# A change to a kernel

A Trainium2 kernel in raw Bass. Each change is traced through the code before it is run; then its result is given, and at the end why.

## The inputs

From the reference program:

~~~python
kernel_name = 'mk_prb_d1_jaxref_r8_32df17'
~~~

The reference program's inputs, by name, type and shape:

~~~text
L0_attn_x: float32 [8, 1024, 128]
L0_attn_W_off: float32 [128, 64]
L0_attn_b_off: float32 [64]
L0_attn_W_attn: float32 [128, 32]
L0_attn_b_attn: float32 [32]
L0_attn_W_out: float32 [128, 128]
L0_attn_b_out: float32 [128]
L0_ffn_router_w: float32 [8, 128]
L0_ffn_expert_bias: float32 [8]
L0_ffn_w1: float32 [8, 256, 128]
L0_ffn_w3: float32 [8, 256, 128]
L0_ffn_w2: float32 [8, 128, 256]
L0_ffn_sw1: float32 [2, 256, 128]
L0_ffn_sw3: float32 [2, 256, 128]
L0_ffn_sw2: float32 [2, 128, 256]
~~~

## The kernel

This version passes the check below. Parts that the changes do not touch are left out, as marked.

~~~python
from contextlib import ExitStack
import numpy as np
import concourse.bass as bass
from concourse import mybir
ALU = mybir.AluOpType
ACT = mybir.ActivationFunctionType
AX = mybir.AxisListType
F32 = mybir.dt.float32
F16 = mybir.dt.float16
I32 = mybir.dt.int32
I16 = mybir.dt.int16
U32 = mybir.dt.uint32
P = 128
BATCH, SEQ = 8, 1024
TOK = BATCH * SEQ
NT = TOK // P
BLK = 512
TPB = BLK // P
NB = TOK // BLK
TPS = SEQ // P
HEADS, POINTS = 8, 4
HP = HEADS * POINTS
E, NSH, HID = 8, 2, 256
NE = E + NSH
CHOICES = 2
PROJ = 2 * HP + E
# ... lines 27 to 29 left out
PAIRS = [(u, v) for u, lo, hi in RUNS for v in range(lo, hi)]
NPAIR = len(PAIRS)
# ... lines 32 to 35 left out
TILES = NT
# ... lines 37 to 39 left out
SLOTS = TILES * P
ROWW = 137
# ... lines 42 to 48 left out
WORDS = -(-TILES // PER_WORD)
# ... lines 50 to 55 left out
W1, W3, W2 = 0, HID, 2 * HID
WCOL = 3 * HID
UNITS = TOK // BLK * NSH * 2
ROUND = 8
PARTS = [(0, 2), (2, 5), (5, 10), (10, 16)]
PART_OF = [k for k, (lo, hi) in enumerate(PARTS) for _ in range(lo, hi)]
ROOT_AT = {1: 1, 2: 4, 3: 9}
PROJ_LAG = 5
CSUM_BLOCK = 8
ATT = 4
# ... lines 66 to 80 stand in the diff
EXTRA_FROM = 8
class Job:
    def __init__(self, t=None, i=None):
        self.t, self.i = t, i
        self.main = t is not None
# ... lines 86 to 98 left out
    job.place = q
# ... lines 100 to 140 left out
def pipeline(eng, total, unroll, peel, parts, begin=lambda g: None):
# ... lines 142 to 146 left out
        for lag, part in parts:
# ... lines 148 to 155 left out
    for s in range(unroll * full, total + last):
        if s % unroll == 0:
            begin(s // unroll)
        for lag, part in parts:
            if s - lag < total:
                part((s - lag) // unroll, (s - lag) % unroll)
def straight(lo, hi, parts):
    for s in range(lo, hi):
# ... lines 164 to 174 stand in the diff
            return ctx.enter_context(nc.sbuf_tensor(name, shape, dt))
        def sem(name):
            return ctx.enter_context(nc.semaphore(name))
        pAB = ctx.enter_context(nc.psum_tensor("pAB", [P, 4, 512], F32))
        pA, pB = pAB[:, 0:2, :], pAB[:, 2:4, :]
        pY = ctx.enter_context(nc.psum_tensor("pY", [P, 2, 512], F32))
        pV = ctx.enter_context(nc.psum_tensor("pV", [P, 2, 512], F32))
        base = sb("base", [P, NT, P], F32)
        rows = sb("rows", [P, NT, ROWW], I32)
        xT = sb("xT", [P, NB, TPB, 2, P], F16)
        wsp = sb("wsp", [P, 2, NE, WCOL], F16)
        whi, wlo = wsp[:, 0], wsp[:, 1]
        wraw = sb("wraw", [P, 2, W2], F32)
        proj = sb("proj", [P, NT, PROJ], F32)
        wp_raw = sb("wp_raw", [P, PROJ], F32)
        wp = sb("wp", [P, 2, PROJ], F16)
# ... lines 191 to 196 stand in the diff
        units = sb("units", [P, 6, 512], F32)
        silu = units[:, 0:2, :]
        xs = units[:, 0:4, :].rearrange("p r (j c) -> p r j c", j=TPB)
        hotT = units[:, 2:6, :].bitcast(F16)
        hbuf = sb("hbuf", [P, 4, 512], F32)
        second = wsp[:, :, :, W2:WCOL].bitcast(F32)
# ... lines 203 to 213 left out
        rt = early[:, 14 * NT:26 * NT].rearrange("p (k t) -> p k t", t=NT)
# ... lines 215 to 217 left out
        scratch_a = free_lo[:, 0:NT * HP]
        scratch_b = free_hi[:, 0:NT * HP]
        member = free_lo[:, 0:256].bitcast(F16).rearrange("p (e t) -> p e t", e=E)
        paired = free_lo[:, 256:1152].bitcast(F16).rearrange("p (g t) -> p g t", g=NPAIR)
        scan = free_lo[:, 1152:2944].rearrange("p (g t) -> p g t", g=NPAIR)
        place = free_hi[:, 0:NPAIR * NT].rearrange("p (g t) -> p g t", g=NPAIR)
        seg = sb("seg", [P, 3, NPAIR], F32)
        seg16 = sb("seg16", [P, 2, NPAIR], F16)
# ... lines 226 to 228 left out
        slot = sb("slot", [P, NT], I32)
# ... lines 230 to 236 left out
        tab_scr = aw_row[:, 2 * NT * HEADS:2 * NT * HEADS + (2 + 2 * E) * NPAIR].rearrange("p (m g) -> p m g", g=NPAIR)
        count = aw_row[:, 15 * P:16 * P]
        aw = rows[:].bitcast(F32).rearrange("p t w -> p (t w)")[:, AW_AT:AW_AT + AW_WORDS].rearrange(
            "p (s t g b h) -> p s t g b h", s=2, t=TPS, g=NG, b=HI16)
        parts = aw_row[:, 0:4 * BLK].rearrange("p (r t c) -> p r t c", r=4, t=2)
        unread = small[:].rearrange("p r c -> p (r c)").bitcast(F16).rearrange("p (r c) -> p r c", r=4)
        wmax = aw_row[:, 0:2 * NT * HEADS].rearrange("p (k t h) -> p k t h", k=2, h=HEADS)
# ... lines 244 to 250 stand in the diff
        proj_i16 = proj[:].bitcast(I16)
        ilo, ihi = proj_i16[:, :, 0:HP], proj_i16[:, :, HP:2 * HP]
        table = sb("table", [P, BATCH, 2, HI16 * GRP], F16)
        attn_all = sb("attn_all", [P, NT], F32)
        row_words = rows[:].rearrange("p t w -> p (t w)")
        xr_flat = row_words[:, 0:TILES * CW].bitcast(F16)
        xrT = xr_flat.rearrange("p (r s k c) -> p r s k c", r=MAIN_STEPS, s=2, k=2)
        meta = row_words[:, TILES * CW:TILES * ROWW].rearrange("p (t m) -> p t m", m=META)
# ... lines 259 to 280 left out
        w2_ready = sem("w2_ready")
# ... lines 282 to 294 left out
        row_in = [sem(f"row_in{r}") for r in range(4)]
# ... lines 296 to 298 left out
        scratch_free = sem("scratch_free")
# ... lines 300 to 308 left out
        seg_kept = sem("seg_kept")
        extras_ready = sem("extras_ready")
        spread_ready = sem("spread_ready")
        sides_done = sem("sides_done")
        sides_ready = sem("sides_ready")
        side_parts = sem("side_parts")
        share_ready = sem("share_ready")
# ... lines 316 to 322 stand in the diff
        clipped = sem("clipped")
        size_ready = sem("size_ready")
        logit_exp = sem("logit_exp")
        tsel_ready = sem("tsel_ready")
        first_done = sem("first_done")
        table_done = sem("table_done")
        table_ready = sem("table_ready")
# ... lines 330 to 335 stand in the diff
        l2 = sem("l2")
        y_read = sem("y_read")
        hot_ready = sem("hot_ready")
        aw_ready = sem("aw_ready")
        hot_turned = [sem(f"hot_turned{r}") for r in range(TURNS)]
# ... lines 341 to 364 left out
        def rows_landed(eng, step):
            n = TURN_ORDER.index(step)
            before = sum(2 if s < MAIN_STEPS else min(2, EXTRAS - 2 * (s - MAIN_STEPS)) for s in TURN_ORDER[n % AHEAD:n + 1:AHEAD])
            eng.wait_ge(d_in[n % AHEAD], 16 * before)
        block = ctx.enter_context(nc.Block())
        @block.sync
        def _(sp):
            for q in range(NQ):
                sp.dma_start(base_blk[:, NB // NQ * q:NB // NQ * (q + 1), :],
                             x_blk[NB // NQ * q:NB // NQ * (q + 1)].rearrange("i p w -> p i w")).then_inc(x_in[q], 16)
                if q == NQ // 2 - 1:
                    for r in range(2):
                        sp.dma_start(wraw[:, r, 0:W2], wall[r, :, 0:W2]).then_inc(w_in[r], 16)
            for dst, src in [(wo[:], w_out), (bo_raw[:], b_out.broadcast_to([P, P]))] + [(c[k][:], const[k]) for k in const if k != "ident"]:
                sp.dma_start(dst, src).then_inc(const_in, 16)
            for r in range(2):
                sp.dma_start(second[:, :, r, :], wall[r, :, W2:WCOL].rearrange("p (h c) -> p h c", h=2)).then_inc(w2_ready, 16)
            for i in range(NB):
                r = i % 4
                sp.wait_ge(rows_lo, i + 1)
                sp.dma_start(xT[:, i].rearrange("p j s c -> p (j s) c"), stage[:, r].rearrange("p j s c -> p (j s c)"),
# ... lines 386 to 399 stand in the diff
                if m >= TURNS:
                    sp.wait_ge(v_done, m + 1 - TURNS)
                sp.dma_start(hotT[:, m % TURNS].rearrange("p (k c) -> p k c", c=P),
                             hot[:, m // 4 % 2, 2 * (m % 4):2 * (m % 4) + 2].rearrange("p s g b h -> p (s g b h)"),
                             transpose=True).then_inc(hot_turned[m % TURNS], 16)
                if m % 4 == 3 and 2 * NSH + m // 4 < NE:
                    e = 2 * NSH + m // 4
                    sp.wait_ge(w_split, e - 1)
                    load_first(e)
            def write_block(i):
                sp.wait_ge(attn_added, i + 1)
                sp.dma_start(out_blk[i], base_blk[:, i, :]).then_inc(out_done, 16)
            def load_extra(a, landed):
                with sp.register(f"extra{a}") as tile:
# ... lines 414 to 420 stand in the diff
                    sp.wait_ge(d_l1, LAST_OF_TURN[n - AHEAD] + 1)
                if step < MAIN_STEPS:
                    sp.dma_start(meta[:, 2 * step:2 * step + 2], sorted_steps[step][:, :, CW:ROWW]).then_inc(d_in[n % AHEAD], 16)
                    sp.dma_start(xrT[:, step].rearrange("p s k c -> p s (k c)"), sorted_halves[step][:, 0:2 * P],
                                 transpose=True).then_inc(d_in[n % AHEAD], 16)
                else:
                    if step == MAIN_STEPS:
                        sp.wait_ge(hot_ready, BATCH)
                        sp.wait_ge(aw_ready, BATCH)
                        sp.wait_ge(extras_ready, 1)
# ... lines 431 to 435 left out
            sp.wait_ge(out_done, 16 * NB)
        @block.tensor
        def _(pe):
            def project(g, r):
# ... lines 440 to 443 left out
                for j in range(TPB):
                    for m, (s, w) in enumerate(((0, 0), (0, 1), (1, 0), (1, 1))):
                        mm = pe.matmul(pV[:, r % 2, j * PROJ:(j + 1) * PROJ],
                                       xT[:, i, j, s, :],
                                       wp[:, w, :], start=(m == 0), stop=(m == 3))
                mm.then_inc(proj_done, 1)
# ... lines 450 to 454 left out
            def routing_products(g, u):
                n = ROUND * g + u
                if n == SEG_UNIT:
                    pe.wait_ge(seg_ready, 1)
                    pe.matmul(pV[:, 0, 0:NPAIR], c["before"][:], seg16[:, 1, :], start=True, stop=False)
                    pe.matmul(pV[:, 0, 0:NPAIR], c["ones"][:], seg16[:, 0, :], start=False, stop=True)
                    pe.matmul(pV[:, 0, 32:32 + NPAIR], c["ones"][:], seg16[:, 0, :], start=True, stop=True)
                    pe.matmul(pV[:, 1, 32:32 + NPAIR], c["ones"][:], seg16[:, 0, :], start=True, stop=True)
                    pe.matmul(pV[0:NPAIR, 1, P:2 * P], seg16[:, 1, :], c["ones"][:], start=True, stop=True).then_inc(seg_done, 1)
                if n == TAB_UNIT:
                    pe.wait_ge(tab_ready, 1)
                    for k in range(2):
                        pe.matmul(pV[0:1, 0, (k + 2) * P:(k + 2) * P + 2 * WORDS], tab16[:, k:k + 1],
# ... lines 468 to 474 stand in the diff
                    for k in range(2):
                        mm = pe.matmul(pV[:, k, :], c["low_sel"][:],
                                       tsel[:, 8 * k:8 * k + 8, :].rearrange("p b c -> p (b c)"), start=True, stop=True)
                    mm.then_inc(table_done, 1)
            def first_products(b, u):
                n, x, h = 8 * b + u, (u // 2) % 2, u % 2
                if past(n, 2):
                    pe.wait_ge(hf_done, n - 1)
                xi = lambda s: xT[:, bass.ds(2 * b + u // 4, 1), :, s, :].rearrange("p o j c -> p (o j) c")
                for bank, col in ((pA, W1), (pB, W3)):
# ... lines 485 to 488 left out
                    mm = pe.matmul(out4, wlo[:, x, w], xi(0), start=False, stop=True)
                mm.then_inc(l1, 1)
            def second_products(b, u):
# ... lines 492 to 494 left out
                pe.wait_ge(hf_done, n + 1)
# ... lines 496 to 498 left out
                for j in range(TPB):
                    o, t = pY[:, u // 4, j * P:(j + 1) * P], slice(j * P, (j + 1) * P)
                    mm = pe.matmul(o, hbuf[:, u % 4, t], second[:, h, x, :], start=False,
                                   stop=(u % 4 == 3), skip_group_check=True)
                mm.then_inc(l2, 1)
            def pick(g, u):
                m = ROUND * (g - ATT) + u
                pe.wait_ge(hot_turned[u % TURNS], 16 * (2 * (g - ATT) + u // TURNS + 1))
                if past(m, 2):
                    pe.wait_ge(v_read, m - 1)
                for k in range(2 * NG):
                    for s in range(2):
                        mm = pe.matmul(pV[:, u % 2, k * 64:(k + 1) * 64], hotT[:, u % TURNS, k * P:(k + 1) * P],
                                       table[:, bass.ds(2 * (g - ATT) + u // 4, 1), s, :].rearrange("p o c -> p (o c)"),
                                       start=(s == 0), stop=(s == 1))
                mm.then_inc(v_done, 1)
            pe.wait_ge(w_split, NSH)
            pe.wait_ge(w2_ready, 16 * NSH)
            pe.wait_ge(small_split, 2)
            pe.wait_ge(share_set, 1)
            shared = [(0, first_products, 0, UNITS), (3, second_products, 0, UNITS)]
# ... lines 520 to 529 stand in the diff
            def load_experts(t):
                if t % (PER_WORD * PER_LOAD) == 0:
                    at = t // PER_WORD
                    _, now = nc.values_load_multi_w_load_instructions(
                        words[0:1, 0, at:min(at + PER_LOAD, WORDS)], engines=(mybir.EngineType.PE,), min_val=0,
                        max_val=2 ** (2 * FIELD * PER_WORD) - 1,
# ... lines 536 to 560 left out
            def spread_sides():
                pe.wait_ge(spread_ready, 1)
                pe.wait_ge(v_read, APAIRS)
                for b in range(2):
                    mm = pe.matmul(pV[:, b, :], c["ones"][:], spread.rearrange("p t m -> p (t m)")[:, b * BLK:(b + 1) * BLK],
                                   start=True, stop=True)
                mm.then_inc(sides_done, 1)
            def r_turn(g, r):
# ... lines 569 to 576 left out
                for k in range(job.experts):
                    for s in range(2):
                        mm = pe.transpose(pT16[:, job.i % 2, k, s, :], xe16[:, 2 * job.i + k, s * P:(s + 1) * P], c["ident"][:])
                mm.then_inc(d_turn, 1)
            def r_first(g, r):
                q = UNROLL * g + r
                job = JOBS[q]
                if q == 0:
                    pe.wait_ge(w_split, NE)
# ... lines 586 to 591 left out
                else:
                    pe.wait_ge(hf_done, UNITS)
                for bank, col, done in ((2 * (q % 2), W1, d_a), (2 * (q % 2) + 1, W3, d_l1)):
                    for k in range(job.experts):
                        x = lambda s: xrT[:, job.step, s, job.t % 2, :] if job.main else xeT[:, job.i % RING, k, s, :]
                        for h in range(2):
                            o = pAB[:, bank, (2 * k + h) * P:(2 * k + h + 1) * P]
                            if job.main:
                                hi, lo = (first_weight(job.t, k, s, col + h * P) for s in range(2))
                            else:
                                e = NSH + COMER[2 * job.i + k + 1]
                                hi, lo = (wsp[:, s, e, col + h * P:col + (h + 1) * P] for s in range(2))
                            pe.matmul(o, hi, x(0), start=True, stop=False)
                            pe.matmul(o, hi, x(1), start=False, stop=False)
                            mm = pe.matmul(o, lo, x(0), start=False, stop=True)
# ... lines 607 to 611 left out
            def r_second(g, r):
# ... lines 613 to 619 left out
                else:
                    pe.wait_ge(y_read, NB)
                for k in range(job.experts):
                    o = pY[:, q % 2, k * P:(k + 1) * P]
                    for h in range(2):
# ... lines 625 to 629 left out
                        mm = pe.matmul(o, hbuf[:, q % 4, c0:c0 + P], w, start=(h == 0), stop=(h == 1))
# ... lines 631 to 634 left out
                mm.then_inc(d_l2, 1)
# ... lines 636 to 646 left out
        def _(act):
            for dst, src in [(wp_raw[:], wproj), (c["ident"][:], const["ident"]), (bp[:], bproj)]:
                act.dma_start(dst, src).then_inc(first_in, 16)
            def split_high(g, r):
                act.wait_ge(w_in[r], 16 * (g + 1))
                nc.scalar.activation(whi[:, bass.ds(2 * g + r, 1), 0:W2].rearrange("p o c -> p (o c)"),
                                     wraw[:, r, 0:W2], ACT.Copy, scale=WS).then_inc(w_split_hi, 1)
            def root(k):
                part = slice(TPB * PARTS[k][0], TPB * PARTS[k][1])
                act.wait_ge(var_ready, k + 1)
                nc.scalar.activation(st[:, 5, part], st[:, 4, part], ACT.Sqrt).then_inc(root_ready, 1)
# ... lines 658 to 674 left out
            def shared_high(g, r):
                i = 4 * g + r
                if i == CSUM_BLOCK:
                    act.wait_ge(const_in, 16 * n_const)
                    nc.scalar.copy(bo[:], bo_raw[:]).then_inc(wp_hi, 1)
# ... lines 680 to 682 left out
            def exponentials(g, u):
                n = ROUND * g + u
                if n == SEG_UNIT + 1:
                    act.wait_ge(seg_done, 1)
                    nc.scalar.copy(count[0:NPAIR, :], pV[0:NPAIR, 1, P:2 * P]).then_inc(count_ready, 1)
                if n == TAB_UNIT + 1:
                    act.wait_ge(tab_done, 1)
                    nc.scalar.copy(seg_keep[:], pV[:, 1, 32:96].rearrange("p (k g) -> p k g", k=2)[:, :, 0:NPAIR]).then_inc(seg_kept, 1)
                if n == GAP_UNIT:
                    act.wait_ge(gap_ready, 1)
                    nc.scalar.activation(rt[:, 5, :], rt[:, 4, :], ACT.Exp).then_inc(gap_exp, 1)
                if n == LOGIT_UNIT:
# ... lines 695 to 700 stand in the diff
                    act.wait_ge(first_done, 1)
# ... lines 702 to 712 stand in the diff
                act.wait_ge(l1, n + 1)
                if past(n, 2):
                    act.wait_ge(hf_done, n - 1)
                nc.scalar.activation(silu[:, u % 2, :], pA[:, u % 2, :], ACT.Silu,
                                     scale=1 / (XS * WS)).then_inc(silu_done, 1)
            def sums(g, u):
                m = ROUND * (g - ATT) + u
# ... lines 720 to 726 left out
            def clear_rows(g, u):
                if u % 2:
                    i = 4 * (g - ATT) + u // 2
                    nc.scalar.activation(yt[:, bass.ds(TPB * i, TPB)], c["ident"][:].unsqueeze(1).broadcast_to([P, TPB, P]),
                                         ACT.Copy, scale=0.0).then_inc(y_cleared, 1)
            def routed_high(g, u):
                if u % 4 == 1:
                    split_high(g - (ATT - 1), u // 4)
            shared = [(0, silu_unit, 0, UNITS)]
            routing = shared[:1] + [(0, exponentials, 0, UNITS)] + shared[1:]
# ... lines 737 to 746 stand in the diff
                if job.main:
                    return
                act.wait_ge(d_turn, job.i + 1)
                if job.i == 0:
                    act.wait_ge(v_done, APAIRS)
                if job.i >= RING:
                    act.wait_ge(d_l1, [j.place for j in JOBS if j.i == job.i - RING][0] + 1)
                nc.scalar.copy(xeT[:, job.i % RING, 0:job.experts], pT16[:, job.i % 2, 0:job.experts]).then_inc(d_xt, 1)
            def r_silu(g, r):
# ... lines 756 to 760 left out
                else:
                    act.wait_ge(hf_done, UNITS)
                    act.wait_ge(l2, UNITS)
                nc.scalar.activation(silu[:, q % 2, 0:job.cols], pAB[:, 2 * (q % 2), 0:job.cols], ACT.Silu,
                                     scale=1 / (XS * WS)).then_inc(d_silu, 1)
                if q == 1:
                    act.wait_ge(sides_done, 1)
                    nc.scalar.copy(sides.rearrange("p t k e -> p (t k e)"), pV[:].rearrange("p b c -> p (b c)")).then_inc(sides_ready, 1)
            pipeline(act, NJOB, UNROLL, NJOB // UNROLL, [(0, r_xt), (2, r_silu)])
        @block.gpsimd
        def _(pool):
            nc.gpsimd.memset(share[:], 2.0 / P).then_inc(share_set, 1)
            def rows_low(g, r):
# ... lines 774 to 776 left out
                nc.gpsimd.tensor_tensor(stage[:, r, :, 1, :], xs[:, r, :, :], stage[:, r, :, 0, :], ALU.subtract).then_inc(rows_lo, 1)
            pipeline(pool, NB, 4, 1, [(0, rows_low)])
            pool.wait_ge(const_in, 16 * n_const)
            nc.gpsimd.tensor_copy(rows[:, :, DEST], c["dest"][:]).then_inc(meta_init, 1)
            pool.wait_ge(cw_pair, 1)
            for m, (choice, k) in enumerate(((5, 8), (4, 9))):
                nc.gpsimd.tensor_tensor(r8[:, choice], r8[:, choice], rt[:, k, :].unsqueeze(2).broadcast_to([P, NT, E]),
                                        ALU.mult).then_inc(cw_part, 1)
            pool.wait_ge(cw_part, 2)
            nc.gpsimd.tensor_tensor(rows32[:, :, CW:CW + E], r8[:, 5], r8[:, 4], ALU.add).then_inc(cw_ready, 1)
            for r in range(4):
                pool.wait_ge(row_in[r], 16 * (NB // 4))
            pool.wait_ge(slot_ready, 1)
            pool.wait_ge(cw_ready, 1)
            pool.wait_ge(meta_init, 1)
            for n, t in enumerate(SORT_ORDER):
                if n < AW_ROWS:
                    pool.wait_ge(hf_done, PACE_FROM + n * (AW_UNIT - PACE_FROM) // AW_ROWS)
# ... lines 795 to 801 stand in the diff
                if t >= OUT_SEMS:
                    pool.wait_ge(d_out[t % OUT_SEMS], 16 * (t // OUT_SEMS))
                pool.sem_inc(pool_go, 1)
                pool.indirect_dma_start(out_rows, bass.IndirectOffsetOnAxis(ap=meta[:, t, DEST - CW:DEST - CW + 1].bitcast(U32), axis=0),
                                        yt[:, t], None, bounds_check=TOK - 1, oob_is_err=False,
                                        compute_op=ALU.add).then_inc(d_out[t % OUT_SEMS], 16)
            pool.wait_ge(out_done, 16 * NB)
# ... lines 809 to 814 left out
        def _(dve):
            v = nc.vector
            steps = [0]
            def then(ins):
                steps[0] += 1
                ins.then_inc(dv, 1)
                dve.wait_ge(dv, steps[0])
            def split_low(g, r):
                row = lambda a: a[:, bass.ds(2 * g + r, 1), 0:W2].rearrange("p o c -> p (o c)")
                dve.wait_ge(w_split_hi, 2 * g + r + 1)
                v.scalar_tensor_tensor(row(wlo), wraw[:, r, 0:W2], WS, row(whi), ALU.mult, ALU.subtract).then_inc(w_split, 1)
            def block_statistics(i):
                if i % (NB // NQ) == 0:
                    dve.wait_ge(x_in[i // (NB // NQ)], 16)
                for t in range(TPB * i, TPB * (i + 1)):
                    ins = v.bn_stats(stats[:, t, :], base[:, t, :])
                ins.then_inc(stats_done, 1)
            def variances(k):
                part = slice(TPB * PARTS[k][0], TPB * PARTS[k][1])
# ... lines 834 to 840 left out
                v.tensor_scalar(st[:, 4, part], st[:, 2, part], 1.0 / P / (2 * XS) ** 2, EPS / (2 * XS) ** 2,
                                ALU.mult, ALU.add).then_inc(var_ready, 1)
            def scales(part):
                row = lambda k: st[:, k, TPB * PARTS[part][0]:TPB * PARTS[part][1]]
                dve.wait_ge(root_ready, part + 1)
# ... lines 846 to 849 left out
                v.scalar_tensor_tensor(row(1), row(0), -0.5, row(7), ALU.mult, ALU.mult).then_inc(scaled, 1)
# ... lines 851 to 856 left out
            v.scalar_tensor_tensor(wp[:, 1, :], wp_raw[:], WS, wp[:, 0, :], ALU.mult, ALU.subtract).then_inc(small_split, 1)
# ... lines 858 to 860 left out
            def later_parts(g, r):
# ... lines 862 to 874 left out
                if i == NB - 1:
# ... lines 876 to 878 left out
                    v.tensor_tensor(bo[P // 2:P, :], bo_raw[P // 2:P, :], bo[P // 2:P, :], ALU.subtract).then_inc(small_split, 1)
            def rows_high(g, r):
                i = 4 * g + r
                dve.wait_ge(xs_ready, i + 1)
                if g:
                    dve.wait_ge(xt_in[r], 16 * g)
                    dve.wait_ge(row_in[r], 16 * g)
                v.tensor_copy(stage[:, r, :, 0, :], xs[:, r, :, :]).then_inc(rows_hi, 1)
            def read_projections(g, r):
                i = 4 * g + r
                dve.wait_ge(proj_done, i + 1)
                v.scalar_tensor_tensor(proj[:, bass.ds(TPB * i, TPB), :],
                                       pV[:, r % 2, 0:TPB * PROJ].rearrange("p (j c) -> p j c", c=PROJ), 1 / (XS * WS),
                                       bp[:].unsqueeze(1).broadcast_to([P, TPB, PROJ]),
                                       ALU.mult, ALU.add).then_inc(proj_read, 1)
# ... lines 894 to 898 left out
            def hf_unit(b, u):
# ... lines 900 to 903 left out
                v.scalar_tensor_tensor(hbuf[:, u % 4, :], pB[:, u % 2, :], 1 / (XS * WS), silu[:, u % 2, :],
                                       ALU.mult, ALU.mult).then_inc(hf_done, 1)
            def add_shared(b, u):
# ... lines 907 to 911 left out
                v.scalar_tensor_tensor(row, pY[:, u // 4, :], 1.0, row, ALU.mult, ALU.add).then_inc(y_read, 1)
            shared_parts = [(0, hf_unit, 0, UNITS), (4, add_shared, 0, UNITS)]
            unit = [0]
            def shared_unit():
                straight(unit[0], unit[0] + 1, shared_parts)
                unit[0] += 1
            dve.wait_ge(proj_read, NB)
# ... lines 919 to 932 left out
            v.tensor_tensor(rt[:, 4, :], rt[:, 2, :], rt[:, 0, :], ALU.subtract).then_inc(gap_ready, 1)
            shared_unit()
            v.tensor_tensor(r8[:, 4], r8[:, 1], wide8(rt[:, 3, :]), ALU.is_equal).then_inc(choice_ready, 1)
# ... lines 936 to 940 left out
            for u, lo, hi in RUNS:
                n = hi - lo
                ins = v.tensor_tensor(paired[:, first_pair:first_pair + n], member[:, lo:hi],
# ... lines 944 to 946 left out
            flat = paired.rearrange("p g t -> p (g t)")
            v.memset(seg16[:, 0, 0:1], 0.0)
            then(v.tensor_tensor_scan(scan.rearrange("p g t -> p (g t)"), flat, flat, 0.0, ALU.add, ALU.max))
            then(v.tensor_copy(seg16[:, 0, 1:NPAIR], scan[:, 0:NPAIR - 1, NT - 1]))
            v.tensor_tensor(seg16[:, 1, :], scan[:, :, NT - 1], seg16[:, 0, :], ALU.subtract).then_inc(seg_ready, 1)
            shared_unit()
            dve.wait_ge(gap_exp, 1)
            then(v.tensor_scalar(rt[:, 6, :], rt[:, 5, :], 1.0, None, ALU.add))
# ... lines 955 to 977 stand in the diff
            part = lambda k, h: pV[0:1, 0, (k + 2) * P + h * WORDS:(k + 2) * P + (h + 1) * WORDS]
            for h in range(2):
                v.tensor_scalar(words[:, h, :], part(1, h), float(2 ** FIELD), None, ALU.mult)
                then(v.tensor_copy(words[:, 2 + h, :], part(0, h)))
            for h in range(2):
# ... lines 983 to 996 stand in the diff
            same = c["same_gather"][:].unsqueeze(1).broadcast_to([P, 8, HI16 * GRP])
            for k in range(2):
                ins = v.tensor_tensor(table[:, 4 * k:4 * k + 4].rearrange("p b s c -> p (b s) c"),
# ... lines 1000 to 1014 stand in the diff
            then(v.scalar_tensor_tensor(fl[0], whole, 0.0, size, ALU.add, ALU.is_gt))
            shared_unit()
            then(v.tensor_tensor(fl[1], whole, fl[0], ALU.subtract))
            shared_unit()
            then(v.tensor_tensor(idx3, fl[1], signs, ALU.mult))
            shared_unit()
            then(v.tensor_scalar(ilo, idx3, LO16 - 1, None, ALU.bitwise_and))
            then(v.tensor_scalar(ihi, idx3, 4, HI16 - 1, ALU.logical_shift_right, ALU.bitwise_and))
            v.memset(seg[:, 0, 0:1], 0.0).then_inc(scratch_free, 1)
            shared_unit()
            def one_hot(g, u):
                batch = 2 * (g - ATT) + (u // 4 + 1)
                if u % 4 == 0 and past(batch, 2):
                    for r in range(TURNS):
                        dve.wait_ge(hot_turned[r], 16 * (batch - 1))
                src = proj_i16[:, bass.ds(TPS * batch, TPS), 0:HP].rearrange("p t (g h) -> p t g h", h=GRP)
                for k in range(LO16 // 4 * (u % 4), LO16 // 4 * (u % 4 + 1)):
                    ins = v.tensor_scalar(hot[:, (u // 4 + 1) % 2, :, :, k, :], src, float(k), None, ALU.is_equal)
                if u % 4 == 3:
                    ins.then_inc(hot_ready, 1)
            def weighted_high(g, u):
                batch, quarter = 2 * (g - ATT) + (u + 2) // 4, (u + 2) % 4
# ... lines 1037 to 1044 stand in the diff
                for k in range(HI16 // 4 * quarter, HI16 // 4 * (quarter + 1)):
                    ins = v.scalar_tensor_tensor(aw[:, (u + 2) // 4 % 2, :, :, k, :], src, float(k), w, ALU.is_equal, ALU.mult)
                if quarter == 3:
                    ins.then_inc(aw_ready, 1)
            def weigh(g, u):
                m = ROUND * (g - ATT) + u
                if past(m, 2):
                    dve.wait_ge(attn_saved, m - 1)
                if u % 4 == 0:
                    dve.wait_ge(aw_ready, 2 * (g - ATT) + (u // 4 + 1))
                dve.wait_ge(v_done, m + 1)
                v.tensor_tensor(parts[:, u % 2].rearrange("p t c -> p (t c)"), pV[:, u % 2, :],
                                aw[:, u // 4, 2 * (u % 4):2 * (u % 4) + 2].rearrange("p t g a h -> p (t g a h)"),
                                ALU.mult).then_inc(v_read, 1)
# ... lines 1059 to 1069 left out
            def extra_table():
                f = lambda k: seg[:, k, :]
                dve.wait_ge(seg_kept, 1)
# ... lines 1073 to 1078 left out
                v.scalar_tensor_tensor(active[:], f(0), 0.0, f(1), ALU.is_gt, ALU.mult).then_inc(extras_ready, 1)
            def spread_out(g, u):
                if ROUND * g + u == SPREAD_UNIT:
                    for r in range(TURNS):
                        dve.wait_ge(hot_turned[r], 16 * (BATCH - 1))
                    v.tensor_tensor(spread, c["ident"][:, 0:TILES].unsqueeze(2).broadcast_to([P, TILES, 2 * E]),
                                    tab_f[:, 2:2 + 2 * E].unsqueeze(1).broadcast_to([P, TILES, 2 * E]),
                                    ALU.mult).then_inc(spread_ready, 1)
            def table_of_extras(g, u):
                if ROUND * g + u == UNITS - 1:
                    extra_table()
            start, end = ROUND * ATT, UNITS
            both = shared_parts[:1] + [(0, one_hot, start + 4, end - 4), (2, weigh, start, end),
# ... lines 1092 to 1098 stand in the diff
                first = REG_LOAD * (UNROLL * g + r) + 1
                last = min(first + REG_LOAD, NPAIR)
                if first >= last:
                    return
                dve.wait_ge(extras_ready, 1)
                _, tiles = nc.values_load_multi_w_load_instructions(
# ... lines 1105 to 1107 left out
            def r_hf(g, r):
# ... lines 1109 to 1114 left out
                v.scalar_tensor_tensor(hbuf[:, q % 4, 0:job.cols], pAB[:, 2 * (q % 2) + 1, 0:job.cols], 1 / (XS * WS), silu[:, q % 2, 0:job.cols],
                                       ALU.mult, ALU.mult).then_inc(d_hf, 1)
            def side_products(g, r):
                job = JOBS[UNROLL * g + r]
                if job.main and job.turns:
# ... lines 1120 to 1124 left out
                    v.tensor_tensor(side_scr[:, job.step % 2], meta32[:, 2 * job.step:2 * job.step + 2, 0:E].unsqueeze(2).broadcast_to([P, 2, 2, E]),
                                    sides[:, 2 * job.step:2 * job.step + 2], ALU.mult).then_inc(side_parts, 1)
            def side_sums(g, r):
                job = JOBS[UNROLL * g + r]
                if job.main and job.turns:
                    dve.wait_ge(side_parts, job.step + 1)
                    v.tensor_reduce(share_w[:, 2 * job.step:2 * job.step + 2], side_scr[:, job.step % 2], AX.X, ALU.add).then_inc(share_ready, 1)
            def extra_shares(g, r):
# ... lines 1133 to 1136 left out
                for k in range(job.experts):
                    a = 2 * job.i + k + 1
                    v.tensor_tensor(extra_w[:, a:a + 1], xe32[:, a - 1, CW + COMER[a]:CW + COMER[a] + 1], active[:, a:a + 1],
                                    ALU.mult).then_inc(extra_parts, 1)
            def y_first(g, r):
# ... lines 1142 to 1144 left out
                if q == 0:
                    dve.wait_ge(y_cleared, NB)
                if job.main:
# ... lines 1148 to 1150 left out
                    v.scalar_tensor_tensor(yt[:, job.t], pY[:, q % 2, 0:P], share_w[:, job.t, 0:1], yt[:, job.t],
                                           ALU.mult, ALU.add).then_inc(y_half, 1)
# ... lines 1153 to 1159 left out
            def y_second(g, r):
# ... lines 1161 to 1165 left out
                if job.main:
                    v.scalar_tensor_tensor(yt[:, job.t], pY[:, q % 2, P:2 * P], share_w[:, job.t, 1:2], yt[:, job.t],
                                           ALU.mult, ALU.add).then_inc(d_y, 1)
# ... lines 1169 to 1176 left out
            def r_attention(g, r):
                q = UNROLL * g + r
                for tile in range(ADDS * q, min(ADDS * (q + 1), NT)):
                    ins = add_attention(tile)
# ... lines 1181 to 1186 left out
def kernel(**inputs):
# ... lines 1188 to 1196 left out
    wall = np.concatenate([w1.transpose(0, 2, 1), w3.transpose(0, 2, 1), by_half], axis=2)
# ... lines 1198 to 1215 left out
~~~

## The check

Each version is built for the chip and then run in the instruction-level simulator with its race detector on. The run must end, and the outputs must be finite and agree with the reference within bounds. A version can fail by a data race, a semaphore race, a deadlock, NaN or inf, wrong values, a read of memory that it has not written, or a refusal by the build. The simulator fills memory that was never written with NaN and refuses most reads of bytes that still belong to an earlier tile.

## Change 1, to the kernel above

~~~diff
--- before.py
+++ after.py
@@ -66,15 +66,19 @@
 APAIRS = NT // 2
 TURNS = 4
 ROWS_UNIT = 4
-GAP_UNIT, SEG_UNIT, TAB_UNIT, TABLE_UNIT, LOGIT_UNIT, SIZE_UNIT = 3, 6, 10, 12, 12, 14
+GAP_UNIT, SEG_UNIT, TAB_UNIT, PLACE_UNIT, TABLE_UNIT = 3, 6, 8, 11, 14
+OFFSET_UNIT, LOGIT_UNIT, ABS_UNIT, WHOLE_UNIT, SIGN_UNIT = 7, 10, 13, 14, 15
 SPREAD_UNIT = UNITS - 4
 REG_LOAD = 4
+SECONDS_FROM = 23
 PACE_FROM, PACE = 9, 50
 AW_WORDS = 2 * TPS * HI16 * HP
 AW_AT = NT * P // 2
-AW_TILES = list(range(AW_AT // ROWW, -(-(AW_AT + AW_WORDS) // ROWW)))
-SORT_ORDER = AW_TILES + [t for t in range(NT) if t not in AW_TILES]
-AW_ROWS = len(AW_TILES)
+AW_TILES = [list(range((AW_AT + AW_WORDS // 2 * k) // ROWW, -(-(AW_AT + AW_WORDS // 2 * (k + 1)) // ROWW))) for k in range(2)]
+FIRST_SORT = AW_TILES[0]
+SECOND_SORT = [t for t in AW_TILES[1] if t not in FIRST_SORT]
+SORT_ORDER = FIRST_SORT + SECOND_SORT + [t for t in range(NT) if t not in FIRST_SORT + SECOND_SORT]
+AW_ROWS = len(FIRST_SORT) + len(SECOND_SORT)
 AW_UNIT = 27
 ADDS = 3
 AHEAD, OUT_SEMS = 8, 8
@@ -164,11 +168,6 @@
         for lag, part, first, last in parts:
             if first <= s - lag < last:
                 part((s - lag) // ROUND, (s - lag) % ROUND)
-def rounds(eng, lo, hi, parts):
-    with eng.Fori(lo, hi) as g:
-        for u in range(ROUND):
-            for lag, part, _, _ in parts:
-                part(g + (u - lag) // ROUND, (u - lag) % ROUND)
 def layer_kernel(nc, x, wall, wproj, bproj, w_out, b_out, const, out, sorted_rows, y_rows):
     with ExitStack() as ctx:
         def sb(name, shape, dt):
@@ -191,6 +190,7 @@
         bp = sb("bp", [P, PROJ], F32)
         wo = sb("wo", [P, P], F32)
         csum = sb("csum", [P, P], F32)
+        ident32 = sb("ident32", [P, P], F32)
         bo_raw = sb("bo_raw", [P, P], F32)
         bo = sb("bo", [P, P], F16)
         share = sb("share", [P, P], F16)
@@ -244,7 +244,7 @@
         fl16 = [free_hi[:, NT * HP:].bitcast(F16), hot_row[:, 0:NT * HP]]
         idx = free_lo[:, NT * HP:].bitcast(I16)
         size = scratch_b.rearrange("p (t k) -> p t k", k=HP)
-        whole = scratch_a.bitcast(I32).rearrange("p (t k) -> p t k", k=HP)
+        whole = scratch_a.bitcast(I16)[:, 0:NT * HP].rearrange("p (t k) -> p t k", k=HP)
         signs = hot_row[:, 2 * NT * HP:3 * NT * HP].rearrange("p (t k) -> p t k", k=HP)
         offsets = proj[:, :, 0:HP]
         weight = proj[:, :, HP:2 * HP]
@@ -316,7 +316,12 @@
         y_cleared = sem("y_cleared")
         y_half = sem("y_half")
         extra_parts = sem("extra_parts")
+        offset_ready = sem("offset_ready")
+        offset_added = sem("offset_added")
+        place_ready = sem("place_ready")
+        place_done = sem("place_done")
         slot_ready = sem("slot_ready")
+        ident_ready = sem("ident_ready")
         tab_ready = sem("tab_ready")
         tab_done = sem("tab_done")
         logit_ready = sem("logit_ready")
@@ -330,6 +335,7 @@
         csum_done = sem("csum_done")
         sorted_in = sem("sorted_in")
         first_sorted = sem("first_sorted")
+        second_sorted = sem("second_sorted")
         l1 = sem("l1")
         silu_done = sem("silu_done")
         hf_done = sem("hf_done")
@@ -386,14 +392,15 @@
                              transpose=True).then_inc(xt_in[r], 16)
                 sp.dma_start(rows[:, TPB * i:TPB * (i + 1), 0:CW], stage[:, r].rearrange("p j s c -> p j (s c)").bitcast(I32)
                              ).then_inc(row_in[r], 16)
-            sp.wait_ge(scratch_free, 1)
-            for e in range(NSH, NE):
-                sp.dma_start(second[:, :, e, :], wall[e, :, W2:WCOL].rearrange("p (h c) -> p h c", h=2)).then_inc(w2_ready, 16)
             def load_first(e):
                 sp.dma_start(wraw[:, e % 2, 0:W2], wall[e, :, 0:W2]).then_inc(w_in[e % 2], 16)
             for e in range(NSH, 2 * NSH):
                 sp.wait_ge(w_split, e - 1)
                 load_first(e)
+            sp.wait_ge(scratch_free, 1)
+            for e in range(NSH, NE):
+                sp.wait_ge(hf_done, SECONDS_FROM + e - NSH)
+                sp.dma_start(second[:, :, e, :], wall[e, :, W2:WCOL].rearrange("p (h c) -> p h c", h=2)).then_inc(w2_ready, 16)
             for m in range(APAIRS):
                 if m % 4 == 0:
                     sp.wait_ge(hot_ready, m // 4 + 1)
@@ -414,7 +421,8 @@
                     sp.reg_load(tile, segi[0:1, 1, a:a + 1])
                     at = nc.s_assert_within(sp.snap(tile), 0, TILES - 1, skip_runtime_bounds_check_because="clamped")
                     sp.dma_start(xe[:, a - 1], sorted_tiles[bass.ds(at, 1)].rearrange("o p w -> p (o w)")).then_inc(landed, 16)
-            sp.wait_ge(first_sorted, 16 * AW_ROWS)
+            sp.wait_ge(first_sorted, 16 * len(FIRST_SORT))
+            sp.wait_ge(second_sorted, 16 * len(SECOND_SORT))
             sp.wait_ge(sorted_in, 16 * (NT - AW_ROWS))
             for n, step in enumerate(TURN_ORDER):
                 if n >= AHEAD:
@@ -468,7 +476,15 @@
                                   c["pack"][:].rearrange("p s w -> p (s w)"), start=True, stop=True)
                     pe.wait_ge(count_ready, 1)
                     pe.matmul(pV[:, 1, 64:64 + NPAIR], count[0:NPAIR, :], c["away"][0:NPAIR, :], start=True, stop=True).then_inc(tab_done, 1)
+                if n == PLACE_UNIT:
+                    pe.wait_ge(ident_ready, 1)
+                    pe.wait_ge(seg_kept, 1)
+                    pe.wait_ge(place_ready, 1)
+                    for a in range(NPAIR):
+                        mm = pe.matmul(pV[:, 1, 256:256 + NT], ident32[:], place[:, a, :], start=(a == 0), stop=(a == NPAIR - 1))
+                    mm.then_inc(place_done, 1)
                 if n == TABLE_UNIT:
+                    pe.wait_ge(slot_ready, 1)
                     pe.wait_ge(tsel_ready, 1)
                     pe.wait_ge(first_done, 2)
                     pe.wait_ge(seg_kept, 1)
@@ -520,10 +536,10 @@
             routing = shared[:1] + [(0, routing_products, 0, UNITS)] + shared[1:]
             both = shared[:1] + [(2, pick, ROUND * ATT, UNITS)] + shared[1:]
             straight(0, 2 * ROUND, routing)
-            rounds(pe, 2, ATT, shared[:1] + shared[1:])
+            straight(2 * ROUND, ROUND * ATT, shared[:1] + shared[1:])
             pe.wait_ge(table_ready, 1)
             straight(ROUND * ATT, ROUND * (ATT + 1), both)
-            rounds(pe, ATT + 1, UNITS // ROUND, both)
+            straight(ROUND * (ATT + 1), UNITS, both)
             FIRST, SECOND = 2, 4
             FIRST_LEAD = SECOND - FIRST + 1
             loaded = []
@@ -695,6 +711,7 @@
                     act.wait_ge(logit_ready, 1)
                     nc.scalar.activation(weight, weight, ACT.Exp).then_inc(logit_exp, 1)
                 if n == ROWS_UNIT:
+                    nc.scalar.copy(ident32[:], c["ident"][:]).then_inc(ident_ready, 1)
                     for r in range(4):
                         act.wait_ge(xt_in[r], 16 * (NB // 4))
                     nc.scalar.copy(first_x[:].rearrange("p (b s) -> p b s", s=2), xT[:, 0:NB:2, 0, :, 0]).then_inc(first_done, 1)
@@ -702,11 +719,20 @@
                     for k in range(2 * BATCH):
                         a = nc.scalar.activation(tsel[:, k, :], c["high_mask"][:], ACT.Copy, scale=first_x[:, k:k + 1])
                     a.then_inc(first_done, 1)
-                if n == SIZE_UNIT:
+                for half in range(2):
+                    if n == OFFSET_UNIT + half:
+                        act.wait_ge(offset_ready, 1)
+                        for a in range(NPAIR // 2 * half, NPAIR // 2 * (half + 1)):
+                            ins = nc.scalar.activation(place[:, a, :], scan[:, a, :], ACT.Identity, bias=seg[:, 0, a:a + 1])
+                        ins.then_inc(offset_added, 1)
+                if n == ABS_UNIT:
                     act.wait_ge(clipped, 1)
+                    act.wait_ge(place_done, 1)
                     nc.scalar.activation(size, offsets, ACT.Abs).then_inc(size_ready, 1)
+                if n == WHOLE_UNIT:
                     act.wait_ge(size_ready, 1)
                     nc.scalar.copy(whole, size).then_inc(size_ready, 1)
+                if n == SIGN_UNIT:
                     nc.scalar.activation(signs, offsets, ACT.Sign).then_inc(size_ready, 1)
             def silu_unit(b, u):
                 n = 8 * b + u
@@ -737,10 +763,10 @@
             both = shared + [(3, sums, ROUND * ATT, UNITS), (0, clear_rows, ROUND * ATT, UNITS),
                              (0, routed_high, ROUND * ATT, UNITS)]
             straight(0, 2 * ROUND, routing)
-            rounds(act, 2, ATT, shared)
+            straight(2 * ROUND, ROUND * ATT, shared)
             act.wait_ge(scratch_free, 1)
             straight(ROUND * ATT, ROUND * (ATT + 1), both)
-            rounds(act, ATT + 1, UNITS // ROUND, both)
+            straight(ROUND * (ATT + 1), UNITS, both)
             straight(UNITS, UNITS + 3, both)
             def r_xt(g, r):
                 job = JOBS[UNROLL * g + r]
@@ -795,7 +821,8 @@
                 else:
                     pool.wait_ge(hf_done, AW_UNIT + (n - AW_ROWS) * (PACE_FROM + PACE - AW_UNIT) // (NT - AW_ROWS))
                 pool.indirect_dma_start(sorted_rows, bass.IndirectOffsetOnAxis(ap=slot[:, t:t + 1].bitcast(U32), axis=0),
-                                        rows[:, t, :], None, bounds_check=SLOTS - 1).then_inc(first_sorted if n < AW_ROWS else sorted_in, 16)
+                                        rows[:, t, :], None, bounds_check=SLOTS - 1
+                                        ).then_inc(first_sorted if t in FIRST_SORT else second_sorted if t in SECOND_SORT else sorted_in, 16)
             def r_send(job):
                 t = job.t
                 pool.wait_ge(d_y, max(job.place, LAST_EXTRA) + 1)
@@ -955,23 +982,29 @@
             then(v.reciprocal(rt[:, 8, :], rt[:, 6, :]))
             v.tensor_tensor(rt[:, 9, :], rt[:, 8, :], rt[:, 5, :], ALU.mult).then_inc(cw_pair, 1)
             shared_unit()
+            weight4 = weight.rearrange("p t (h k) -> p t h k", k=POINTS)
+            wide4 = lambda a: a.unsqueeze(3).broadcast_to([P, NT, HEADS, POINTS])
+            then(v.tensor_reduce(wmax[:, 0], weight4, AX.X, ALU.max))
+            shared_unit()
             assert unit[0] >= SEG_UNIT
             dve.wait_ge(seg_done, 1)
-            then(v.scalar_tensor_tensor(seg[:, 0, :], pV[:, 0, 0:NPAIR], -1.0, seg16[:, 0, :], ALU.add, ALU.subtract))
-            then(v.tensor_tensor(place, scan, seg[:, 0, :].unsqueeze(2).broadcast_to([P, NPAIR, NT]), ALU.add))
-            shared_unit()
-            then(v.tensor_tensor(place, place, paired, ALU.mult))
-            then(v.tensor_reduce(rt[:, 0, :], place.rearrange("p g t -> p t g"), AX.X, ALU.add))
-            v.tensor_copy(slot[:], rt[:, 0, :]).then_inc(slot_ready, 1)
-            shared_unit()
+            v.scalar_tensor_tensor(seg[:, 0, :], pV[:, 0, 0:NPAIR], -1.0, seg16[:, 0, :], ALU.add, ALU.subtract).then_inc(offset_ready, 1)
             then(v.scalar_tensor_tensor(tab_scr, pV[:, 0, 32:32 + NPAIR].unsqueeze(1).broadcast_to([P, 2 + 2 * E, NPAIR]),
                                         c["tile_start"][:], c["pair_step"][:], ALU.is_le, ALU.mult))
             then(v.tensor_reduce(tab_f[:], tab_scr, AX.X, ALU.add))
             v.tensor_copy(tab16[:], tab_f[:, 0:2]).then_inc(tab_ready, 1)
             shared_unit()
-            weight4 = weight.rearrange("p t (h k) -> p t h k", k=POINTS)
-            wide4 = lambda a: a.unsqueeze(3).broadcast_to([P, NT, HEADS, POINTS])
-            then(v.tensor_reduce(wmax[:, 0], weight4, AX.X, ALU.max))
+            v.tensor_tensor(weight4, weight4, wide4(wmax[:, 0]), ALU.subtract).then_inc(logit_ready, 1)
+            shared_unit()
+            fl = [a.rearrange("p (t k) -> p t k", k=HP) for a in fl16]
+            idx3 = idx.rearrange("p (t k) -> p t k", k=HP)
+            for r in range(4):
+                dve.wait_ge(row_in[r], 16 * (NB // 4))
+            v.tensor_scalar(offsets, offsets, 127.5, -128.0, ALU.min, ALU.max).then_inc(clipped, 1)
+            shared_unit()
+            assert unit[0] > OFFSET_UNIT + 1
+            dve.wait_ge(offset_added, 2)
+            v.tensor_tensor(place, place, paired, ALU.mult).then_inc(place_ready, 1)
             shared_unit()
             assert unit[0] >= TAB_UNIT
             dve.wait_ge(tab_done, 1)
@@ -983,14 +1016,18 @@
                 then(v.tensor_tensor(words[:, h, :], words[:, h, :], words[:, 2 + h, :], ALU.bitwise_or))
             then(v.tensor_scalar(words[:, 1, :], words[:, 1, :], 2 * HALF * FIELD, None, ALU.logical_shift_left))
             then(v.tensor_tensor(words[:, 0, :], words[:, 0, :], words[:, 1, :], ALU.bitwise_or))
-            v.memset(seg[:, 0, 1:2], 0.0).then_inc(tsel_ready, 1)
-            v.tensor_tensor(weight4, weight4, wide4(wmax[:, 0]), ALU.subtract).then_inc(logit_ready, 1)
-            shared_unit()
-            fl = [a.rearrange("p (t k) -> p t k", k=HP) for a in fl16]
-            idx3 = idx.rearrange("p (t k) -> p t k", k=HP)
-            for r in range(4):
-                dve.wait_ge(row_in[r], 16 * (NB // 4))
-            v.tensor_scalar(offsets, offsets, 127.5, -128.0, ALU.min, ALU.max).then_inc(clipped, 1)
+            v.memset(seg[:, 2, 1:2], 0.0).then_inc(tsel_ready, 1)
+            shared_unit()
+            assert unit[0] >= LOGIT_UNIT
+            dve.wait_ge(logit_exp, 1)
+            then(v.tensor_reduce(wmax[:, 1], weight4, AX.X, ALU.add))
+            shared_unit()
+            assert unit[0] > PLACE_UNIT
+            dve.wait_ge(place_done, 1)
+            v.tensor_copy(slot[:], pV[:, 1, 256:256 + NT]).then_inc(slot_ready, 1)
+            then(v.reciprocal(wmax[:, 0], wmax[:, 1]))
+            shared_unit()
+            then(v.tensor_tensor(weight4, weight4, wide4(wmax[:, 0]), ALU.mult))
             shared_unit()
             assert unit[0] >= TABLE_UNIT
             dve.wait_ge(table_done, 1)
@@ -1000,15 +1037,7 @@
                                       pV[:, k, :].rearrange("p (g c) -> p g c", g=8), same, ALU.mult)
             ins.then_inc(table_ready, 1)
             shared_unit()
-            assert unit[0] >= LOGIT_UNIT
-            dve.wait_ge(logit_exp, 1)
-            then(v.tensor_reduce(wmax[:, 1], weight4, AX.X, ALU.add))
-            shared_unit()
-            then(v.reciprocal(wmax[:, 0], wmax[:, 1]))
-            shared_unit()
-            then(v.tensor_tensor(weight4, weight4, wide4(wmax[:, 0]), ALU.mult))
-            shared_unit()
-            assert unit[0] >= SIZE_UNIT
+            assert unit[0] >= SIGN_UNIT
             dve.wait_ge(clipped, 1)
             dve.wait_ge(size_ready, 3)
             dve.wait_ge(cw_ready, 1)
@@ -1037,8 +1066,10 @@
                 if quarter == 0:
                     if past(batch, 2):
                         dve.wait_ge(v_read, 4 * (batch - 1))
+                    elif batch == 0:
+                        dve.wait_ge(first_sorted, 16 * len(FIRST_SORT))
                     else:
-                        dve.wait_ge(first_sorted, 16 * AW_ROWS)
+                        dve.wait_ge(second_sorted, 16 * len(SECOND_SORT))
                 tiles = bass.ds(TPS * batch, TPS)
                 src = proj_i16[:, tiles, HP:2 * HP].rearrange("p t (g h) -> p t g h", h=GRP)
                 w = proj[:, tiles, HP:2 * HP].rearrange("p t (g h) -> p t g h", h=GRP)
@@ -1092,7 +1123,7 @@
                                        (0, weighted_high, start, end - 2),
                                        (0, routed_low, start, end)] + shared_parts[1:]
             straight(start, start + ROUND, both)
-            rounds(dve, ATT + 1, UNITS // ROUND - 1, both)
+            straight(ROUND * (ATT + 1), UNITS - ROUND, both)
             straight(UNITS - ROUND, UNITS + 4, both + [(0, spread_out, UNITS - ROUND, UNITS), (4, table_of_extras, UNITS - ROUND, UNITS)])
             extra_tile = {}
             def load_tiles(g, r):
~~~

### Trace

**Step 1. Hunks in order.**
- Constants: new units (TAB 8, PLACE 11, TABLE 14, OFFSET 7, LOGIT 10, ABS 13, WHOLE 14, SIGN 15), `SECONDS_FROM`, and `AW_TILES` split in halves.
- `rounds` is deleted.
- `ident32`, 512 bytes per partition, is added.
- `whole` becomes int16 in the first half of `scratch_a`.
- Six semaphores are added.
- SP: `load_first(2)` and `load_first(3)` precede the `scratch_free` wait, the `second` loads also wait on `hf_done`, and the sorted wait is split.
- PE: `PLACE_UNIT` matmuls into `pV[:, 1, 256:320]`, and a `slot_ready` wait before the table.
- ACT: `ident32` copy, 28 biased activations into `place`, and the size work split over three units.
- The Fori loops become `straight` on PE, ACT and DVE.
- Pool: the sort semaphores are split.
- DVE: the routing sequence is reordered, and `weighted_high` waits per half.

**Step 2. Sort halves.** `AW_AT` = 64·128/2 = 4096. The 64-column table slices and the 128-column `hotT` slices fit `HI16` 8, so `AW_WORDS` = 2·8·8·32 = 4096. Half 0 is words 4096..6144, tiles 29..44. Half 1 is 6144..8192, tiles 44..59. `FIRST_SORT` has 16 tiles and `SECOND_SORT` 15, so `AW_ROWS` stays 31. Tile 44 straddles; it belongs to the first set, which DVE awaits in batch 0 before batch 1 writes. The waits of 256, 240 and 528 are each the whole of their semaphore, as the Trainium skill demands for a DMA count. SP waits on all three before it overwrites `rows`.

**Step 3. Can the new sequence deadlock?** PE at step T first runs `first_products`, which needs hf_done T-1. A signal consumed at T must therefore come from DVE before its `shared_unit` T+1. Let s be DVE's unit at `seg_ready`. Part of the count before it is left out. The old asserts give s+2≥6, s+6≥10 and s+8≥12, so s≥4; three of them are tight at s=4.
With s=4:
- `offset_ready` and `tab_ready` at unit 7, needed by steps 7 and 8.
- `logit_ready` at 8, needed at 10.
- `clipped` at 9, needed at 13.
- `place_ready` at 10, needed at 11.
- `tsel_ready` at 11, needed at 14.
- `slot_ready` at 13, needed at 14.

DVE's own waits: `offset_added` at unit 10 from ACT step 8; `tab_done` at 11 from PE step 8; `logit_exp` at 12 from ACT step 10; `place_done` at 13 from PE step 11; `table_done` at 15 from PE step 14; `size_ready` 3 at 16 from ACT step 15. Every assert holds. At s=5 all still fit; the first to break would be `offset_ready` at s=6, and nothing printed points there.

**Step 4. Cross waits between PE and ACT.** PE step 8 waits `count_ready` from ACT step 7. There the count copy stands ahead of the `OFFSET_UNIT` wait, and that wait needs only DVE's signal after `seg_done`. ACT step 9 waits `tab_done` from PE step 8. PE step 11 waits `seg_kept` from ACT step 9. ACT step 13 waits `place_done` from PE step 11. All point backwards, so no cycle appears.

**Step 5. PSUM bank 1.** Does the `start` of the place group harm live data there? The skill says it clears bits over the bank and not data. The count region was read before `count_ready`, which PE awaited at step 8, and columns 32:96 before `seg_kept`. The 28 matmuls run consecutively on PE, so no other `start` falls inside the group. DVE may still read `words` from bank 0, a different bank. The table overwrites bank 1 only after `pe.wait_ge(slot_ready, 1)`, whose increment sits on the copy reading columns 256:320. Bank 0 is covered by `tsel_ready`. Columns 256:320 fit one bank.

**Step 6. Values and legality.** Both matmul operands are float32 in SBUF. Identity times each `place[:, a]`, summed over a=0..27, equals the removed reduction over pairs. Halves 0..13 and 14..27 cover every pair. The bias `seg[:, 0, a:a+1]` is a [P,1] pointer, which ACTIVATE accepts, and Identity with it computes scan plus offset. The copy to `slot` reads PSUM on VectorE, which is allowed.

**Step 7. Scratch overlaps.** `place` is `free_hi` 0:1792 and `size` is `free_hi` 0:2048: Abs waits `place_done`, so PE has read `place`. `whole` now takes `free_lo` words 0:1024, overlapping `member` and `paired`. The last read of `paired` is the multiply carrying `place_ready`, which precedes `place_done`. `idx` from word 2048 overlaps `scan`; ACT's reads of it ended before `offset_added` 2. The int16 range holds 128. `tab_scr` begins at word 1024 of `aw_row`, just after `wmax`, and `count` is 1920:2048, so the earlier `wmax` reduce hits neither.

**Step 8. `seg` hazards.** ACT reads `seg[:, 0]` in units 7 and 8. The `tsel_ready` memset moved to row 2, and the `scratch_free` memset on row 0 follows `offset_added`. The offset write is not wrapped in `then`, yet no DVE instruction there reads it; ACT waits on its own increment.

**Step 9. Exponentials and sizes.** The subtraction uses `wmax[:, 0]` after a `then`. `wmax[:, 0]` is rewritten by the reciprocal only after `logit_exp`, which follows the subtraction. WHOLE waits `size_ready` 1 for Abs. `ilo`/`ihi` overwrite the offsets after `size_ready` 3, hence after Sign has read them.

**Step 10. SP moves.** `load_first(2)` and `load_first(3)` wait `w_split` 1 and 2, so the splits that read those `wraw` slots are done. Whether another view shares `wraw` is in left-out lines; none printed does. The `second` loads wait hf_done 23..30, which DVE reaches before pick begins at step 34, so SP's later `hot_turned` work is not caught in a cycle. `scratch_free` still precedes those loads.

**Step 11. Unrolling and `ident32`.** `straight` calls the same parts with integers; at steps 40..55 on DVE the bounds 36..60 cut nothing off. All three printed uses of `rounds` are replaced. `ident32` is filled by ACT from `c["ident"]`; the `first_in` wait is in left-out lines, and PE waits `ident_ready`. The SBUF total cannot be formed from the printed lines; growth is 512 bytes.

**Step 12. Weighing.** No fault was found. The riskiest new access is the fp32 accumulation of `place` in bank 1, closed by `seg_kept` and `place_ready` before it and `slot_ready` after it. What remains open is the unit count hidden before `seg_ready`, space, and views sharing `wraw`. The forecast is a pass.

Verdict before the run: it passes the check (chance of passing: 81 in 100).

### Result

The version passed the check. It also gave the right result on a Trainium2 chip.

## Why change 1 passed

A near version failed with a data race:

~~~text
PsumBankConflict: PSUM bank conflict (core 0): PE WRITE(pV) and the earlier Activation READ(pV) both use PSUM bank 7, partitions 0-31, and nothing orders them: the earlier instruction is Activation instruction #134 and engine PE is only synchronized with Activation instructions through #133.
Prior Instruction I-13347 : ACT TensorCopy wait:S[tab_done]>=1 out=[dt.float32@seg_keep_set:[[56, 128], [1, 56]]] in=[dt.float32@pV_set+544:[[1024, 128], [32, 2], [1, 28]]]  update:S[seg_kept]++1
[cut]
~~~

From that version to this one (the hunks that bear on the fault; 7 others are left out):

~~~diff
--- before.py
+++ after.py
@@ -482,4 +479,5 @@
                 if n == PLACE_UNIT:
                     pe.wait_ge(ident_ready, 1)
+                    pe.wait_ge(seg_kept, 1)
                     pe.wait_ge(place_ready, 1)
                     for a in range(NPAIR):
~~~

The easiest place to break is PSUM bank 7, `pV[:, 1]`. ACT reads columns 32:96 there in the `seg_keep` copy after `tab_done`. At `PLACE_UNIT` PE then writes columns 256:320 of the same bank. `pe.wait_ge(seg_kept, 1)` orders the two; the column ranges being disjoint does not. The PSUM skill page states that rule: guard by bank and quadrant, not by address.

The near version lacked that one wait. Its message names the pair: PE WRITE(pV) against the Activation TensorCopy from `pV_set+544`, which is 512 + 32, updating `seg_kept`. PE was synchronized only through Activation #133, and the copy is #134.

The other waits fall short. At step 11 PE has `hf_done` 10, which covers units 0 to 9. ACT's `silu_unit` 9 runs before the copy in step 9, so #133 is likely that activation. `place_ready` does not help either: DVE issues that multiply after `offset_added`, from ACT step 8, and before its own `tab_done` wait.

In the passing kernel before the change, PE's later write of this bank, the table product, was protected by its own `seg_kept` wait at `TABLE_UNIT`. The place product is a new, earlier write. Seven other hunks between the near version and this one are not printed; the message names only this pair of accesses.

The trace in hindsight. The forecast was right. Steps 4 and 5 decided it, naming `seg_kept` as the order between ACT's read of columns 32:96 and the PE products, and step 12 ranked that access riskiest.

Step 11 is false in "All three printed uses of `rounds` are replaced": there are five calls, two on PE, two on ACT and one on DVE, all replaced.

Steps 3, 10, 11 and 12 left the hidden unit count, `wraw` views, the `first_in` wait and the space total open. The pass settles that the build fits and that no deadlock or race was reported in this run. The chip result was right as well.

To carry over. When a new matmul writes free columns of a PSUM bank, check that PE waits on every other engine's earlier read of that bank and quadrant, including reads issued after the last instruction PE's existing waits cover.
